# A change to a kernel

A Trainium2 kernel in raw Bass. Each change is traced through the code before it is run; then its result is given, and at the end why.

## The inputs

From the reference program:

~~~python
kernel_name = 'mk_gnn_preln_d4_gnn_r32_3507f9'
~~~

The reference program's inputs, by name, type and shape:

~~~text
x: float32 [3125, 256]
src: int32 [50000]
dst: int32 [50000]
edge_weight: float32 [50000]
edge_weight_n2: float32 [50000]
L0_gnn_W1: float32 [256, 512]
L0_gnn_b1: float32 [512]
L0_gnn_g1: float32 [512]
L0_gnn_bt1: float32 [512]
L0_gnn_W2: float32 [512, 256]
L0_gnn_b2: float32 [256]
L0_gnn_g2: float32 [256]
L0_gnn_bt2: float32 [256]
L0_gnn_eps_gin: float32 []
L1_gnn_gamma: float32 [256]
L1_gnn_beta: float32 [256]
L1_gnn_W_in: float32 [256, 256]
L1_gnn_b_in: float32 [256]
L1_gnn_W_out: float32 [256, 256]
L1_gnn_b_out: float32 [256]
L1_gnn_W_x2i: float32 [512, 512]
L1_gnn_b_x2i: float32 [512]
L1_gnn_W_h2h: float32 [256, 512]
L2_gnn_eps: float32 [1]
L2_gnn_W1: float32 [256, 256]
L2_gnn_b1: float32 [256]
L2_gnn_g1: float32 [256]
L2_gnn_be1: float32 [256]
L2_gnn_W2: float32 [256, 256]
L2_gnn_b2: float32 [256]
L2_gnn_g2: float32 [256]
L2_gnn_be2: float32 [256]
L3_gnn_W1: float32 [512, 512]
L3_gnn_b1: float32 [512]
L3_gnn_W2: float32 [512, 256]
L3_gnn_b2: float32 [256]
~~~

## The kernel

This version passes the check below. Parts that the changes do not touch are left out, as marked.

~~~python
import concourse.bass as bass
from concourse import mybir
from contextlib import ExitStack
P = 128
N = 3125
D = 256
E = 50000
EP = 125
EC = E // EP
NB = -(-N // P)
LAST = N - (NB - 1) * P
NP = NB * P
SP_IT = 5
CH_IT = 2 * SP_IT
ITERS = -(-(E + NB * (P - 1)) // (P * CH_IT))
CHUNKS = ITERS * CH_IT
SB = 5
assert CH_IT % SB == 0 and EP * EC == E
LEAD = 2
HID = 512
W = 448
NT = -(-N // W)
LN_EPS = 1e-5
SC = 10
SIT = EC // (2 * SC)
NORM_AT = 4
SPLIT = 5
RING = 5
PIT = SIT - NORM_AT
ROUNDS = EC // (PIT * RING)
COLS = ROUNDS * RING
FIELDS = 7
PARTS = FIELDS - 2
assert PIT * COLS == EC
MID = N // 2
PFS = 3
GROUP = 5
def rows(t):
    return LAST if t == NB - 1 else P
def width(n):
    return min(W, N - n * W)
def cols(n):
    return slice(n * W, n * W + width(n))
def gnn_kernel(nc, a, out):
    f32, bf16, f16, i32 = mybir.dt.float32, mybir.dt.bfloat16, mybir.dt.float16, mybir.dt.int32
    ALU, ACT, AX = mybir.AluOpType, mybir.ActivationFunctionType, mybir.AxisListType
    ds = bass.ds
    table = nc.dram_tensor("table", [N, D], f32).ap()
    qtable = nc.dram_tensor("qtable", [N, HID], f32).ap()
    xpark = nc.dram_tensor("xpark", [N, D], f32).ap()
    degrow = nc.dram_tensor("degrow", [1, N], f32).ap()
    recs_dram = [nc.dram_tensor(f"recs_{k}", [P * CHUNKS, 4], f32).ap() for k in range(SPLIT)]
    ctx = ExitStack()
    with ctx:
        def sb(name, shape, dt):
            return ctx.enter_context(nc.sbuf_tensor(name, shape, dt))
        def sem(name):
            return ctx.enter_context(nc.semaphore(name))
        def sems(name, n):
            return [sem(f"{name}{k}") for k in range(n)]
        x = sb("x", [P, NB * D], f32)
        xt = x[:, :].rearrange("p (t f) -> p t f", t=NB)
        TTm = sb("TT", [P, 2 * N], f32)
        TT = TTm[:, :].rearrange("p (k n) -> p k n", k=2)
        acc = sb("acc", [P, 2 * 3 * NP], f32)
        sums = [acc[:, o * 3 * NP:(o + 1) * 3 * NP].rearrange("p (k n) -> p k n", k=3) for o in range(2)]
        Hm = sb("H", [P, 4 * NP + 260], f32)
        H = Hm[:, 0:4 * NP].rearrange("p (k n) -> p k n", k=4)
        Tm = Hm[:, 0:NB * D].rearrange("p (t f) -> p t f", t=NB)
# ... lines 70 to 76 left out
        W1e = Hm[:, w0:w0 + 2048].rearrange("p (k n) -> p k n", k=4)
        recs = [sb(f"rec{o}", [P, CHUNKS, 4], f32) for o in range(2)]
        Wm = sb("Wm", [P, 2048], f32)
        W1a = Wm[:, 0:1024].rearrange("p (k n) -> p k n", k=2)
        W2a = Wm[:, 1024:2048].rearrange("p (k n) -> p k n", k=4)
        W1c = Wm[:, 0:512].rearrange("p (k n) -> p k n", k=2)
        W2c = Wm[:, 512:1024].rearrange("p (k n) -> p k n", k=2)
        W2e = Wm[:, 1024:2048].rearrange("p (k n) -> p k n", k=4)
        b1bc = Wm[:, 0:HID]
        oh = sb("oh", [P, CH_IT, P], f32)
        iota1 = sb("iota1", [P, P], f32)
        ident = sb("ident", [P, P], f32)
        identb = sb("identb", [P, P], bf16)
        ones = sb("ones", [P, P], f32)
        stg_idx = sb("stg_idx", [P, CH_IT], i32)
        stg_lw = sb("stg_lw", [P, CH_IT, 3], f32)
        blk_tabs = sb("blk_tabs", [64, CHUNKS], i32)
        blk_tab = [blk_tabs[32 * o:32 * o + 1, :] for o in range(2)]
        vec = sb("vec", [P, 48], f32)
        lnst = sb("lnst", [P, GROUP, 6], f32)
        lnmv = sb("lnmv", [P, NB, 2], f32)
        lnr = sb("lnr", [P, NB], f32)
        lnb = sb("lnb", [P, NB], f32)
        bst = sb("bst", [P, 4, NT, 6], f32)
        bmv = sb("bmv", [P, 4, 2], f32)
        bA = sb("bA", [P, 4], f32)
        bC = sb("bC", [P, 4], f32)
        epst = sb("epst", [P, 1], f32)
        mask = acc[0:EP, 0:NB * EC // 2].bitcast(bf16).rearrange("p (b c) -> p b c", b=NB)
        run0 = NB * EC // 2
        run = acc[0:EP, run0:run0 + NB * EC].rearrange("p (b c) -> p b c", b=NB)
        key_i = [Hm[0:EP, 0:EC].bitcast(i32), Hm[0:EP, EC:2 * EC].bitcast(i32)]
        wts = [Hm[0:EP, 2 * EC:3 * EC], Hm[0:EP, 3 * EC:4 * EC]]
        ti = Hm[0:EP, 4 * EC:5 * EC].bitcast(i32)
# ... lines 111 to 151 left out
        AB, GT = quad[0:2], quad[2:4]
        U = sums[0]
        PT = acc[:, 0:NB * 3 * HID // 2].bitcast(bf16).rearrange("p (b r f) -> p b r f", b=NB, r=3)
# ... lines 155 to 158 left out
        QS = 5
# ... lines 160 to 162 left out
        deg = TT[:, 0, :]
        rdeg = TT[:, 1, :]
# ... lines 165 to 173 left out
        NVEC = len(VCOL) + 2
        def v(name, k=None):
            o, n = VCOL[name]
            return vec[:, o:o + n] if k is None else vec[:, o + k:o + k + 1]
        ps = [ctx.enter_context(nc.psum_tensor(f"ps{b}", [P, 512], f32)) for b in range(8)]
        flip_bank = ps[SB + 2][:, 0:P].bitcast(bf16).rearrange("p (c n) -> p c n", n=P)
        def spread_bank(c):
            return ps[SB + c % 2][:, :]
        def sum_bank(c):
            return ps[c % SB][:, :]
        CONSTS = 13
        edges_loaded = sem("edges_loaded")
# ... lines 186 to 212 left out
        bn_var = sem("bn_var")
        bn_std = sem("bn_std")
        bn_ready = sem("bn_ready")
        act_ready = sem("act_ready")
        staged = sem("staged")
        landed = sems("landed", SP_IT)
        hot = sem("hot")
        summed = sem("summed")
        added = sem("added")
        sums_clear = sem("sums_clear")
        last_clear = sem("last_clear")
        z_ready = sem("z_ready")
        scaled = sem("scaled")
        u_ready = sem("u_ready")
        deg_stored = sem("deg_stored")
        deg_loaded = sem("deg_loaded")
        parked = sem("parked")
        unparked = sem("unparked")
        q_stored = sems("q_stored", QS)
        wdiff = sem("wdiff")
        p_sum = sem("p_sum")
        p_hi = sem("p_hi")
        p_ready = sem("p_ready")
        flipped = sem("flipped")
        flip_copied = sem("flip_copied")
        spread = sem("spread")
        joined = sem("joined")
        relued = sem("relued")
        out_stored = sem("out_stored")
        fills = [0] * 8
        jobs = {}
        def plan(stage, count, banks=range(8)):
            banks = list(banks)
            jobs[stage] = []
            for k in range(count):
                b = banks[k % len(banks)]
                fills[b] += 1
                jobs[stage].append((b, fills[b]))
        TG = [(g, min(4, NB - 4 * g)) for g in range(-(-NB // 4))]
        for o in range(2):
            plan(f"count{o}", 1, [6 + o])
        plan("T0", 2 * len(TG), range(PARTS, 8))
        plan("up0", 4 * NT)
        plan("down0", 2 * NT)
        plan("back0", NB)
        plan("T1", 2 * len(TG))
        jobs["ab1"], jobs["gates1"] = [], []
        banks = iter(range(16 * NT))
        def plan_more(stage):
            for _ in range(4):
                b = next(banks) % 8
                fills[b] += 1
                jobs[stage].append((b, fills[b]))
        plan_more("ab1")
        for n in range(NT):
            if n + 1 < NT:
                plan_more("ab1")
            plan_more("gates1")
        plan("back1", NB)
        plan("T2", 2 * len(TG))
        plan("up2", 2 * NT)
        plan("down2", 2 * NT)
        plan("back2", NB)
        plan("T3", 2 * len(TG))
        plan("q3", NB)
        plan("p3", NB)
        plan("down3", 2 * NT)
        plan("back3", NB)
        def wait_filled(eng, stage, k):
            b, c = jobs[stage][k]
            eng.wait_ge(filled[b], c)
            return ps[b]
        def wait_emptied(eng, stage, k):
            b, c = jobs[stage][k]
            eng.wait_ge(emptied[b], c)
        def bank(stage, k):
            return jobs[stage][k][0]
        def block_starts(eng, o, row, first, count):
            at = row * CH_IT + first
            return nc.values_load_multi_w_load_instructions(
                blk_tab[o][:, ds(at, count)], engines=[eng], min_val=0, max_val=(NB - 1) * P,
                skip_runtime_bounds_check_because="a count of blocks times their nodes")[1]
        def iterations(eng, n, body, between=None):
            with eng.Fori(n * ITERS, (n + 1) * ITERS - 1) as i:
                body(i, False)
            if between is not None:
                between()
            body((n + 1) * ITERS - 1, True)
        def ahead(i, j, d, last):
            if j + d < SP_IT:
                return i, j + d
            return None if last else (i + 1, j + d - SP_IT)
        PASSES = [(0, None, 0), (0, 1, 0), (1, 2, 1), (1, 1, 0), (0, None, 0)]
        ORDER = ["count1", "count0", "T0", "up0", "down0", "back0", "T1", "ab1", "gates1", "back1", "T2", "up2",
                 "down2", "back2", "T3", "q3", "p3", "down3", "back3"]
        block = ctx.enter_context(nc.Block())
        @block.sync
        def _(sp):
            def edge_view(name):
                return a[name].rearrange("(p c) -> p c", p=EP)
            sp.dma_start(key_i[0], edge_view("dst")).then_inc(edges_loaded, 16)
            sp.dma_start(key_i[1], edge_view("src")).then_inc(edges_loaded, 16)
# ... lines 315 to 317 left out
            def tiles(dram):
                return (dram[0:nfull * P, :].rearrange("(t p) f -> p t f", p=P), dram[nfull * P:N, :])
            main, tail = tiles(a["x"])
            sp.dma_start(xt[:, 0:nfull, :], main).then_inc(x_loaded, 16)
# ... lines 322 to 325 left out
            sp.dma_start(vec[:, eps_col[0]:eps_col[0] + 1],
                         a["L0_gnn_eps_gin"].to_broadcast([P, 1])).then_inc(vec_loaded, 16)
            sp.dma_start(vec[:, eps_col[2]:eps_col[2] + 1],
                         a["L2_gnn_eps"].to_broadcast([P, 1])).then_inc(vec_loaded, 16)
            def weight(dst, name, s):
                sp.dma_start(dst, a[name].rearrange("(k p) n -> p k n", p=P)).then_inc(s, 16)
# ... lines 332 to 336 left out
            def store_table(layer):
                for gidx in range(NB // GROUP):
                    sp.wait_ge(normed, layer * NB + (gidx + 1) * GROUP)
                    t0, t1 = gidx * GROUP, (gidx + 1) * GROUP
                    full = min(t1, nfull)
                    sp.dma_start(table[t0 * P:full * P, :].rearrange("(t p) f -> p t f", p=P),
                                 Tm[:, t0:full, :]).then_inc(tab_written, 16)
                sp.dma_start(table[nfull * P:N, :], Tm[0:LAST, nfull, :]).then_inc(tab_written, 16)
            store_table(0)
            for k in range(SPLIT):
                sp.wait_ge(sc_done[k], 16 * (EC // SPLIT))
                sp.dma_start(recs[1][:, :, :] if k == 0 else part[k - 1],
                             recs_dram[k].rearrange("(p c) r -> p c r", p=P)).then_inc(rec_loaded, 16)
            sp.wait_ge(added, CHUNKS + SB)
            sp.dma_start(degrow, sums[0][0:1, 2, 0:N]).then_inc(deg_stored, 16)
            b, c = jobs["down0"][-1]
            sp.wait_ge(filled[b], c)
            weight(W1c, "L2_gnn_W1", w_loaded[2])
            weight(W2c, "L2_gnn_W2", w_loaded[2])
            weight(W2e, "L3_gnn_W2", w_loaded[3])
            weight(Win, "L1_gnn_W_in", w_loaded[1])
            weight(Wout, "L1_gnn_W_out", w_loaded[1])
            weight(Wx2i, "L1_gnn_W_x2i", w_loaded[1])
            weight(Wh2h, "L1_gnn_W_h2h", w_loaded[1])
            store_table(1)
            store_table(2)
            b, c = jobs["gates1"][-1]
            sp.wait_ge(filled[b], c)
            weight(W1e, "L3_gnn_W1", w_loaded[3])
            b, c = jobs["down2"][-1]
            sp.wait_ge(filled[b], c)
            sp.dma_start(b1bc, a["L3_gnn_b1"].rearrange("(o n) -> o n", o=1).to_broadcast([P, HID])).then_inc(b1_loaded, 16)
            sp.wait_ge(normed, 4 * NB)
            main, tail = tiles(xpark)
            sp.dma_start(main, xt[:, 0:nfull, :]).then_inc(parked, 16)
            sp.dma_start(tail, xt[0:LAST, nfull, :]).then_inc(parked, 16)
            for t in range(NB):
                wait_emptied(sp, "q3", t)
                sp.dma_start(qtable[t * P:t * P + rows(t), :], qst[0:rows(t), t % QS, :]).then_inc(q_stored[t % QS], 16)
            b, c = jobs["p3"][-1]
            sp.wait_ge(filled[b], c)
            sp.wait_ge(deg_stored, 16)
            sp.dma_start(deg, degrow.to_broadcast([P, N])).then_inc(deg_loaded, 16)
            sp.wait_ge(parked, 32)
            sp.wait_ge(summed, 5 * CHUNKS + CH_IT)
            sp.dma_start(xt[:, 0:nfull, :], main).then_inc(unparked, 16)
            sp.dma_start(xt[0:LAST, nfull, :], tail).then_inc(unparked, 16)
            for gidx in range(NB // GROUP):
                for t in range(gidx * GROUP, (gidx + 1) * GROUP):
                    wait_emptied(sp, "back3", t)
                t0, t1 = gidx * GROUP, (gidx + 1) * GROUP
                full = min(t1, nfull)
                sp.dma_start(out[t0 * P:full * P, :].rearrange("(t p) f -> p t f", p=P),
                             xt[:, t0:full, :]).then_inc(out_stored, 16)
            sp.dma_start(out[nfull * P:N, :], xt[0:LAST, nfull, :]).then_inc(out_stored, 16)
            sp.wait_ge(out_stored, 16 * (NB // GROUP + 1))
        @block.gpsimd
        def _(pool):
            nc.gpsimd.memset(zeros, 0.0).then_inc(consts, 1)
# ... lines 396 to 416 left out
            def scatter_stage(i):
                for q in range(2):
                    pool.wait_ge(sc_staged[q], i + 1)
                    pool.sem_inc(stages_begun, 1)
                    for k in range(SC):
                        s = q * SC + k
                        if not isinstance(i, int) or s >= SPLIT:
                            pool.wait_ge(sc_done[k % SPLIT], 16 * (2 * q + k // SPLIT) + i * (32 * SC // SPLIT))
                            pool.sem_inc(stages_begun, 1)
                        pool.indirect_dma_start(
                            out=recs_dram[k % SPLIT],
                            out_offset=bass.IndirectOffsetOnAxis(ap=sst_idx[:, s:s + 1], axis=0),
                            in_=sst_rec[:, s, :], in_offset=None).then_inc(sc_done[k % SPLIT], 16)
            def gathers(n, src, dst):
                with pool.Fori(n * ITERS, (n + 1) * ITERS) as i:
                    for j in range(SP_IT):
                        pool.wait_ge(staged, i * SP_IT + j + 1)
                        pool.sem_inc(stages_begun, 1)
                        for c in (2 * j, 2 * j + 1):
                            pool.indirect_dma_start(
                                out=dst[:, c, :], out_offset=None, in_=src,
                                in_offset=bass.IndirectOffsetOnAxis(ap=stg_idx[:, c:c + 1], axis=0)
                            ).then_inc(landed[j], 16)
            def table_ready(layer):
                pool.wait_ge(tab_written, 16 * (NB // GROUP + 1) * (layer + 1))
            def clear(which):
                nc.gpsimd.memset(acc[:, which * 3 * NP:(which + 1) * 3 * NP], 0.0).then_inc(sums_clear, 1)
            def all_filled(st):
                b, c = jobs[st][-1]
                pool.wait_ge(filled[b], c)
# ... lines 447 to 455 left out
            for k in range(SPLIT - 1):
                nc.gpsimd.tensor_tensor(recs[1][:, :, :], recs[1][:, :, :], part[k], ALU.add).then_inc(merged, 1)
                pool.wait_ge(merged, k + 1)
            clear(1)
            all_filled("back0")
            pool.wait_ge(deg_stored, 16)
            clear(0)
            table_ready(1)
# ... lines 464 to 476 left out
        def _(act):
            def stage_half(i, q):
                uses = 2 * SC // SPLIT
                if not isinstance(i, int):
                    for k in range(SPLIT):
                        act.wait_ge(sc_done[k], i * (16 * uses) + (0 if q else -8 * uses))
                c0 = i * (2 * SC) + q * SC
                nc.scalar.copy(sst_idx[:, q * SC:(q + 1) * SC], slot[:, ds(c0, SC)])
                nc.scalar.copy(sst_rec[:, q * SC:(q + 1) * SC, :], erec[:, ds(c0, SC), :]).then_inc(sc_staged[q], 1)
            def stage_scatter(first, end):
                with act.Fori(first, end) as i:
                    for q in range(2):
                        stage_half(i, q)
            def weigh(n, m, c):
                act.wait_ge(lo_made, n + 1)
                for k in range(1, 4):
                    last = nc.scalar.activation(val_ring[:, c, k, :], lo_ring[:, c, :], ACT.Copy,
                                                scale=held[:, m, c, 3 + k:4 + k])
                last.then_inc(weighed, 1)
            def deviations(n, t0, m):
                act.wait_ge(ln_ready, n)
                nc.scalar.activation(lnr[:, t0:t0 + m], lnmv[:, t0:t0 + m, 1], ACT.Sqrt,
                                     bias=epst[:, 0:1], scale=1.0).then_inc(std_ready, 1)
            def norm_blocks(n, t0, m):
                act.wait_ge(ln_ready, n)
                for t in range(t0, t0 + m):
                    r = rows(t)
                    nc.scalar.activation(Tm[0:r, t, :], xt[0:r, t, :], ACT.Relu, bias=lnb[0:r, t:t + 1],
                                         scale=lnr[0:r, t:t + 1]).then_inc(normed, 1)
            def norm_rows(layer):
                for g in range(NB // GROUP):
                    n = (layer - 1) * (NB // GROUP) + g + 1
                    deviations(2 * n + 1, g * GROUP, GROUP)
                    norm_blocks(2 * n + 2, g * GROUP, GROUP)
            def take_transposes(layer):
                st = f"T{layer}"
                for g in range(len(TG)):
                    src = wait_filled(act, st, 2 * g)
                    n = min(512, N - 512 * g)
                    nc.scalar.copy(TT[:, 0, 512 * g:512 * g + n], src[:, 0:n]).then_inc(emptied[bank(st, 2 * g)], 1)
            def stage_pair(i, n, j):
                act.wait_ge(summed, i * CH_IT + 2 * j + 2)
                c0 = (i - n * ITERS) * CH_IT + 2 * j
                o = PASSES[n][0]
                nc.scalar.copy(stg_lw[:, 2 * j:2 * j + 2, :], recs[o][:, ds(c0, 2), 1:4])
                nc.scalar.copy(stg_idx[:, 2 * j:2 * j + 2], recs[o][:, ds(c0, 2), 0]).then_inc(staged, 1)
            def stage_pass(n):
                if PASSES[n][0] == 1:
                    act.wait_ge(merged, SPLIT - 1)
                with act.Fori(n * ITERS, (n + 1) * ITERS) as i:
                    for j in range(SP_IT):
                        stage_pair(i, n, j)
            def take_products(st, bias, dst, nf):
                for n in range(NT):
                    for f in range(nf):
                        src = wait_filled(act, st, n * nf + f)
                        nc.scalar.activation(dst[:, f, cols(n)], src[:, 0:width(n)], ACT.Identity, bias=v(bias, f),
                                             scale=1.0).then_inc(emptied[bank(st, n * nf + f)], 1)
            def bn_deviation(k, nf):
                act.wait_ge(bn_var, k)
                nc.scalar.activation(bA[:, 0:nf], bmv[:, 0:nf, 1], ACT.Sqrt, bias=epst[:, 0:1],
                                     scale=1.0).then_inc(bn_std, 1)
                act.wait_ge(bn_ready, k)
            def scale_tiles(dst, nf, func):
                for n in range(NT):
                    for f in range(nf):
                        nc.scalar.activation(dst[:, f, cols(n)], dst[:, f, cols(n)], func, bias=bC[:, f:f + 1],
                                             scale=bA[:, f:f + 1]).then_inc(act_ready, 1)
            act.sem_inc(flip_copied, 1)
            act.wait_ge(order_ready, 1)
# ... lines 547 to 579 left out
            for n in range(NT):
                if n >= 2:
                    act.wait_ge(u_ready, n - 1)
                for f in range(4):
                    src = wait_filled(act, "gates1", n * 4 + f)
# ... lines 585 to 598 left out
            for t in range(NB):
                src = wait_filled(act, "q3", t)
                if t >= QS:
                    act.wait_ge(q_stored[t % QS], 16 * (t // QS))
                nc.scalar.copy(qst[0:rows(t), t % QS, :], src[0:rows(t), :]).then_inc(
                    emptied[bank("q3", t)], 1)
            def p_part(t, part3):
                nc.scalar.copy(PT[0:rows(t), t, part3, :], pf[t % PFS][0:rows(t), :]).then_inc(p_hi, 1)
            for t in range(NB + 1):
                if t < NB:
# ... lines 609 to 615 left out
            def flips(i, j):
                l = i - 4 * ITERS
                act.wait_ge(flipped, l * SP_IT + j + 1)
                act.wait_ge(spread, l * CH_IT + 2 * j + 2)
                nc.scalar.copy(ohT[:, 2 * j:2 * j + 2, :], flip_bank).then_inc(flip_copied, 1)
            def relus(i, j):
                for c in (2 * j, 2 * j + 1):
                    act.wait_ge(joined, (i - 4 * ITERS) * CH_IT + c + 3)
                    nc.scalar.activation(hbuf[:, c, :], hbuf[:, c, :], ACT.Relu).then_inc(relued, 1)
# ... lines 625 to 628 left out
            relus(4 * ITERS, 0)
            def body4(i, last):
                for j in range(SP_IT):
                    for d, do in ((4, lambda i, j: stage_pair(i, 4, j)), (2, flips), (1, relus)):
                        if (nxt := ahead(i, j, d, last)) is not None:
                            do(*nxt)
            iterations(act, 4, body4)
        @block.vector
        def _(dve):
            nstep = [0]
            def link(ins):
                nstep[0] += 1
                ins.then_inc(vstep, 1)
                dve.wait_ge(vstep, nstep[0])
            V = nc.vector
            def sort(o):
# ... lines 645 to 670 left out
                V.tensor_tensor(tot[0:EP, 1:NB], ends[0:EP, 1:NB], ends[0:EP, 0:NB - 1],
                                ALU.subtract).then_inc(totals_ready, 1)
                cnt = wait_filled(dve, f"count{o}", 0)
                link(V.tensor_scalar(srti[:, :], cnt[:, 32:32 + NB], float(P - 1), None, ALU.add))
                link(V.tensor_scalar(srti[:, :], srti[:, :], 7, 7, ALU.arith_shift_right, ALU.logical_shift_left))
# ... lines 676 to 678 left out
                link(V.tensor_tensor(off[e], bend[e], padded[e], ALU.subtract))
                V.tensor_tensor(off[e], off[e], cnt[e, 0:NB], ALU.add).then_inc(emptied[bank(f"count{o}", 0)], 1)
                wait_emptied(dve, f"count{o}", 0)
                link(V.tensor_tensor(off[e], off[e], ends[e], ALU.subtract))
                link(V.scalar_tensor_tensor(off[e], off[e], -1.0, tot[e], ALU.add, ALU.add))
# ... lines 684 to 699 left out
                dve.wait_ge(order_ready, 2 - o)
            def ln_stats(g, back=None):
                stats = []
                for t in range(g * GROUP, (g + 1) * GROUP + 2):
                    if back is not None and t < (g + 1) * GROUP:
                        add_back(back, t)
                    if g * GROUP <= t - 1 < (g + 1) * GROUP:
                        r = rows(t - 1)
                        if back is not None:
                            wait_emptied(dve, back, t - 1)
                        V.bn_stats(lnst[0:r, (t - 1) % GROUP, :], xt[0:r, t - 1, :]).then_inc(vstep, 1)
                        nstep[0] += 1
# ... lines 712 to 717 left out
            def ln_scale(n, sl):
                dve.wait_ge(std_ready, n)
                dve.wait_ge(ln_ready, 2 * n - 1)
                link(V.reciprocal(lnr[:, sl], lnr[:, sl]))
                V.scalar_tensor_tensor(lnb[:, sl], lnmv[:, sl, 0], -1.0, lnr[:, sl], ALU.mult,
                                       ALU.mult).then_inc(ln_ready, 1)
            def layer_norm(layer, back):
                for g in range(NB // GROUP):
                    ln_stats(g, back).then_inc(ln_ready, 1)
                    ln_scale((layer - 1) * (NB // GROUP) + g + 2, slice(g * GROUP, (g + 1) * GROUP))
            def add_back(st, t):
                r = rows(t)
                src = wait_filled(dve, st, t)
                V.tensor_tensor(xt[0:r, t, :], xt[0:r, t, :], src[0:r, 0:D], ALU.add).then_inc(
                    emptied[bank(st, t)], 1)
            def take_transposes(layer):
                st = f"T{layer}"
                for g in range(len(TG)):
                    src = wait_filled(dve, st, 2 * g + 1)
                    n = min(512, N - 512 * g)
                    V.tensor_copy(TT[:, 1, 512 * g:512 * g + n], src[:, 0:n]).then_inc(emptied[bank(st, 2 * g + 1)], 1)
                wait_emptied(dve, st, 2 * len(TG) - 2)
                wait_emptied(dve, st, 2 * len(TG) - 1)
            def make_hot(i, j, wcol):
                dve.wait_ge(staged, i * SP_IT + j + 1)
                for c in (2 * j, 2 * j + 1):
                    if wcol is None:
                        last = V.tensor_scalar(oh[:, c, :], iota1[:, :], stg_lw[:, c, 0:1], None, ALU.is_equal)
                    else:
                        last = V.tensor_scalar(oh[:, c, :], iota1[:, :], stg_lw[:, c, 0:1], stg_lw[:, c, wcol:wcol + 1],
                                               ALU.is_equal, ALU.mult)
                last.then_inc(hot, 1)
            def add_chunk(i, c, dst, block0, slots):
                dve.wait_ge(summed, i * CH_IT + c + 1 + CH_IT)
                dve.wait_ge(added, i * CH_IT + c + SB)
                at = dst[:, 0:slots, ds(block0, P)]
                src = sum_bank(c)[:, 0:slots * P].rearrange("p (k n) -> p k n", k=slots)
                V.tensor_tensor(at, at, src, ALU.add).then_inc(added, 1)
            def sum_pass(n):
                o, wcol, d = PASSES[n]
                def body(i, last):
                    first = block_starts(mybir.EngineType.DVE, o, i - n * ITERS, 0, CH_IT)
                    for j in range(SP_IT):
                        if (nxt := ahead(i, j, LEAD, last)) is not None:
                            make_hot(*nxt, wcol)
                        for c in (2 * j, 2 * j + 1):
                            add_chunk(i, c, sums[d], first[c], 3)
                for j in range(LEAD):
                    make_hot(n * ITERS, j, wcol)
                iterations(dve, n, body)
                dve.wait_ge(added, (n + 1) * CHUNKS + SB)
            def gin_input(col):
                for n in range(NT):
                    for k in range(2):
                        V.scalar_tensor_tensor(sums[0][:, k, cols(n)], TT[:, k, cols(n)], vec[:, col:col + 1],
                                               sums[0][:, k, cols(n)], ALU.mult, ALU.add).then_inc(z_ready, 1)
            def bn_scale(k, nf, gamma, beta):
                for f in range(nf):
                    last = V.bn_aggr(bmv[:, f, :], bst[:, f, :, :].rearrange("p n s -> p (n s)"))
                last.then_inc(bn_var, 1)
                dve.wait_ge(bn_std, k)
                dve.wait_ge(bn_var, k)
                link(V.reciprocal(bA[:, 0:nf], bA[:, 0:nf]))
                link(V.tensor_tensor(bA[:, 0:nf], bA[:, 0:nf], v(gamma), ALU.mult))
                link(V.tensor_tensor(bC[:, 0:nf], bmv[:, 0:nf, 0], bA[:, 0:nf], ALU.mult))
                V.tensor_tensor(bC[:, 0:nf], v(beta), bC[:, 0:nf], ALU.subtract).then_inc(bn_ready, 1)
            def stats_of(st, src, nf):
                last = None
                for n in range(NT):
                    for f in range(nf):
                        wait_emptied(dve, st, n * nf + f)
                        last = V.bn_stats(bst[:, f, n, :], src[:, f, cols(n)])
                link(last)
            def place_edges():
# ... lines 792 to 806 left out
            def take_order():
                dve.wait_ge(placed, 1)
                p = [ps[k][:, 0:CHUNKS] for k in range(PARTS)]
                V.tensor_scalar(recs[0][:, :, 0], p[0], float(MID), None, ALU.add)
                V.tensor_copy(recs[0][:, :, 1], p[1])
                link(V.tensor_copy(recs[0][:, :, 2], p[2]))
                link(V.tensor_tensor(recs[0][:, :, 2], recs[0][:, :, 2], p[3], ALU.add))
                V.tensor_tensor(recs[0][:, :, 2], recs[0][:, :, 2], p[4], ALU.add).then_inc(rec0_ready, 1)
            dve.sem_inc(added, SB)
            dve.sem_inc(joined, 2)
# ... lines 817 to 827 left out
            ln_scale(1, slice(0, NB))
            V.memset(recs[0][:, :, 3], 0.0)
            place_edges()
            take_order()
            dve.wait_ge(vec_loaded, 16 * NVEC)
            V.tensor_scalar(vec[:, eps_col[0]:eps_col[0] + 1], vec[:, eps_col[0]:eps_col[0] + 1], 1.0, None, ALU.add)
            link(V.tensor_scalar(vec[:, eps_col[2]:eps_col[2] + 1], vec[:, eps_col[2]:eps_col[2] + 1], 1.0, None,
                                 ALU.add))
            dve.wait_ge(sc_staged[1], SIT)
            take_transposes(0)
            dve.wait_ge(sums_clear, 1)
            for k in range(SPLIT):
                dve.wait_ge(sc_done[k], 16 * (EC // SPLIT))
            sum_pass(0)
            gin_input(eps_col[0])
            stats_of("up0", H, 4)
            bn_scale(1, 4, "L0_gnn_g1", "L0_gnn_bt1")
            for n in range(NT):
                for f in range(2):
                    k = n * 2 + f
                    src = wait_filled(dve, "down0", k)
                    V.scalar_tensor_tensor(U[:, f, cols(n)], src[:, 0:width(n)], v("L0_gnn_b2", f), TT[:, f, cols(n)],
                                           ALU.add, ALU.add).then_inc(emptied[bank("down0", k)], 1)
            stats_of("down0", U, 2)
            bn_scale(2, 2, "L0_gnn_g2", "L0_gnn_bt2")
            layer_norm(1, "back0")
            take_transposes(1)
            for n in range(NT):
                for f in range(2):
                    last = V.bn_stats(bst[:, f, n, :], TT[:, f, cols(n)])
            link(last)
            bn_scale(3, 2, "L1_gnn_gamma", "L1_gnn_beta")
# ... lines 860 to 862 left out
            def finish(n):
                w, q = width(n), n % 2
                wait_emptied(dve, "gates1", 4 * n + 3)
                t = AB[q][:, 0:2, 0:w]
                link(V.tensor_tensor(t, TT[:, :, cols(n)], GT[q][:, 2:4, 0:w], ALU.subtract))
                link(V.tensor_tensor(t, t, GT[q][:, 0:2, 0:w], ALU.mult))
                V.tensor_tensor(U[:, 0:2, cols(n)], t, GT[q][:, 2:4, 0:w], ALU.add).then_inc(u_ready, 1)
            def linear_in(n):
                if n >= 2:
                    dve.wait_ge(u_ready, n - 1)
                for q in range(2):
                    for f in range(2):
                        src = wait_filled(dve, "ab1", 4 * n + 2 * q + f)
                        V.scalar_tensor_tensor(AB[n % 2][:, 2 * q + f, 0:width(n)], sums[q][:, 2, cols(n)],
                                               v("L1_gnn_b_out" if q else "L1_gnn_b_in", f), src[:, 0:width(n)],
                                               ALU.mult, ALU.add).then_inc(emptied[bank("ab1", 4 * n + 2 * q + f)], 1)
            def shift(n):
                for q in range(2):
                    for k in range(2):
                        if n == 0:
                            dve.wait_ge(scaled, 2 * q + k + 1)
                        V.scalar_tensor_tensor(sums[q][:, k, cols(n)], sums[q][:, 2, cols(n)], bC[:, k:k + 1],
                                               sums[q][:, k, cols(n)], ALU.mult, ALU.add).then_inc(z_ready, 1)
            shift(0)
            for n in range(NT):
# ... lines 888 to 908 left out
            def p_written(t, part3):
                return max(1, 2 * t) if part3 == 0 else min(2 * t + 3, 2 * NB)
            for t in range(NB + 2):
                if t < NB:
                    r = rows(t)
                    src = wait_filled(dve, "p3", t)
                    if t >= PFS:
                        dve.wait_ge(p_ready, t - PFS + 1)
                    V.tensor_tensor(pf[t % PFS][0:r, :], src[0:r, :], b1bc[0:r, :],
                                    ALU.add).then_inc(emptied[bank("p3", t)], 1)
                if 1 <= t <= NB:
                    r, p = rows(t - 1), pf[(t - 1) % PFS]
                    dve.wait_ge(p_hi, p_written(t - 1, 0))
                    V.tensor_tensor(p[0:r, :], p[0:r, :], PT[0:r, t - 1, 0, :], ALU.subtract).then_inc(p_sum, 1)
                if t >= 2:
                    r, p = rows(t - 2), pf[(t - 2) % PFS]
                    dve.wait_ge(p_hi, p_written(t - 2, 1))
                    V.tensor_tensor(PT[0:r, t - 2, 2, :], p[0:r, :], PT[0:r, t - 2, 1, :],
# ... lines 927 to 932 left out
            def hots(i, j):
                make_hot(i, j, None)
            def join(i, j):
                dve.wait_ge(landed[j], 32 * i + 32)
                for c in (2 * j, 2 * j + 1):
                    dve.wait_ge(spread, (i - 4 * ITERS) * CH_IT + c + 1 + CH_IT)
                    V.tensor_tensor(hbuf[:, c, :], hbuf[:, c, :], spread_bank(c), ALU.add).then_inc(joined, 1)
            def add_hidden(i, j, start):
                for c in (2 * j, 2 * j + 1):
                    add_chunk(i, c, H, start[c], 4)
            hots(4 * ITERS, 0)
            hots(4 * ITERS, 1)
            join(4 * ITERS, 0)
            def body4(i, last):
                first = block_starts(mybir.EngineType.DVE, 0, i - 4 * ITERS, 0, CH_IT)
                for j in range(SP_IT):
                    if (nxt := ahead(i, j, 2, last)) is not None:
                        hots(*nxt)
                    if j >= 1:
                        add_hidden(i, j - 1, first)
                    if (nxt := ahead(i, j, 1, last)) is not None:
                        join(*nxt)
                add_hidden(i, SP_IT - 1, first)
            def degrees():
                dve.wait_ge(deg_loaded, 16)
                link(V.tensor_scalar(rdeg, deg, 1e-8, None, ALU.add))
                link(V.reciprocal(rdeg, rdeg))
            iterations(dve, 4, body4, degrees)
            dve.wait_ge(added, 5 * CHUNKS + SB)
            for n in range(NT):
                for f in range(2):
                    k = n * 2 + f
                    src = wait_filled(dve, "down3", k)
                    b, c = jobs["down3"][k]
                    V.scalar_tensor_tensor(U[:, f, cols(n)], deg[:, cols(n)], v("L3_gnn_b2", f), src[:, 0:width(n)],
                                           ALU.mult, ALU.add).then_inc(emptied[b], 1)
                    dve.wait_ge(emptied[b], c)
                    V.tensor_tensor(U[:, f, cols(n)], U[:, f, cols(n)], rdeg[:, cols(n)], ALU.mult).then_inc(u_ready, 1)
            dve.wait_ge(unparked, 32)
            for t in range(NB):
                add_back("back3", t)
        @block.tensor
        def _(pe):
            mm = nc.tensor.matmul
            def take_bank(st, k):
                b, c = jobs[st][k]
                if c > 1:
                    pe.wait_ge(emptied[b], c - 1)
                return ps[b]
            def done(ins, st, k):
                ins.then_inc(filled[bank(st, k)], 1)
            def counts(o, turn):
                pe.wait_ge(totals_ready, turn)
                dst = take_bank(f"count{o}", 0)
                tot = srt[0:EP, 1, :]
                mm(dst[0:EP, 0:NB], tri, tot, start=True, stop=True)
                done(mm(dst[:, 32:32 + NB], ones[0:EP, :], tot, start=True, stop=True), f"count{o}", 0)
            def transposes(layer):
                st = f"T{layer}"
                for g, (g0_, m) in enumerate(TG):
                    pe.wait_ge(normed, layer * NB + 4 * g + m)
                    for k in range(2):
                        dst = take_bank(st, 2 * g + k)
                        for t in range(4 * g, 4 * g + m):
                            r = rows(t)
                            o = (t - 4 * g) * P
                            last = nc.tensor.transpose(dst[:, o:o + r], Tm[0:r, t, k * P:(k + 1) * P],
                                                       ident[0:r, 0:r])
                        done(last, st, 2 * g + k)
            def back(st, ready, count):
                for t in range(NB):
                    r = rows(t)
                    pe.wait_ge(ready, count(min(NT - 1, (t * P + r - 1) // W)))
                    dst = take_bank(st, t)
                    for k in range(2):
                        last = nc.tensor.transpose(dst[0:r, k * P:(k + 1) * P], U[:, k, t * P:t * P + r],
                                                   ident[:, :])
                    done(last, st, t)
            def drained():
                for b in range(8):
                    if fills_at[0][b]:
                        pe.wait_ge(emptied[b], fills_at[0][b])
            fills_at = [[0] * 8]
            def before(stage):
                b0 = [0] * 8
                for name in ORDER[:ORDER.index(stage)]:
                    for b, c in jobs[name]:
                        b0[b] = max(b0[b], c)
                fills_at[0] = b0
                drained()
            def sum_pass(n):
                with pe.Fori(n * ITERS, (n + 1) * ITERS) as i:
                    for j in range(SP_IT):
                        pe.wait_ge(hot, i * SP_IT + j + 1)
                        pe.wait_ge(landed[j], 32 * i + 32)
                        for c in (2 * j, 2 * j + 1):
                            pe.wait_ge(added, i * CH_IT + c + 1)
                            for k in range(3):
                                lhs = rowsbuf[:, c, k * P:(k + 1) * P] if k < 2 else ones[:, :]
                                last = mm(sum_bank(c)[:, k * P:(k + 1) * P], lhs, oh[:, c, :], start=True, stop=True)
                            last.then_inc(summed, 1)
                pe.wait_ge(added, (n + 1) * CHUNKS + SB)
            def products(st, n, nf, terms, k0=0):
                for f in range(nf):
                    dst = take_bank(st, k0 + f)
                    for m, (w, src) in enumerate(terms):
                        last = mm(dst[:, 0:width(n)], w[:, f * P:(f + 1) * P], src, start=(m == 0),
                                  stop=(m == len(terms) - 1))
                    done(last, st, k0 + f)
            def up(st, w, nf, z0):
                for n in range(NT):
                    pe.wait_ge(z_ready, z0 + 2 * (n + 1))
                    products(st, n, nf, [(w[:, k, :], sums[0][:, k, cols(n)]) for k in range(2)], n * nf)
            def down(st, w, nk, a0):
                for n in range(NT):
                    if a0 is not None:
                        pe.wait_ge(act_ready, a0 + nk * (n + 1))
                    products(st, n, 2, [(w[:, k, :], H[:, k, cols(n)]) for k in range(nk)], n * 2)
            pe.sem_inc(summed, CH_IT)
            pe.sem_inc(spread, CH_IT)
            pe.sem_inc(used, RING)
            pe.wait_ge(consts, CONSTS)
            counts(1, 1)
            counts(0, 2)
            pe.wait_ge(order_ready, 2)
            for k in range(PARTS):
                mm(ps[k][:, 0:CHUNKS], zero16[:, 0:P], zero16, start=True, stop=False)
            with pe.Fori(0, PIT) as i:
                for k0 in range(COLS):
                    c = k0 % RING
                    pe.wait_ge(made, i * COLS + k0 + 2)
                    pe.wait_ge(weighed, i * COLS + k0 + 1)
# ... lines 1065 to 1075 left out
            up("up0", W1a, 4, 0)
            down("down0", W2a, 4, 0)
            back("back0", act_ready, lambda n: 4 * NT + 2 * (n + 1))
            transposes(1)
            before("ab1")
            sum_pass(1)
            sum_pass(2)
            pe.wait_ge(w_loaded[1], 64)
            pe.wait_ge(act_ready, 8 * NT)
            def linear_in(n):
                pe.wait_ge(z_ready, 2 * NT + 4 * (n + 1))
                if n >= 2:
                    pass
                for q, w in ((0, Win), (1, Wout)):
                    products("ab1", n, 2, [(w[:, k, :], sums[q][:, k, cols(n)]) for k in range(2)], 4 * n + 2 * q)
            linear_in(0)
            for n in range(NT):
                if n + 1 < NT:
                    linear_in(n + 1)
                for f in range(4):
                    b, c = jobs["ab1"][4 * n + f]
                    pe.wait_ge(emptied[b], c)
                products("gates1", n, 4, [(Wx2i[:, k, :], AB[n % 2][:, k, 0:width(n)]) for k in range(4)]
                         + [(Wh2h[:, k, :], TT[:, k, cols(n)]) for k in range(2)], 4 * n)
            back("back1", u_ready, lambda n: n + 1)
            transposes(2)
            before("up2")
# ... lines 1103 to 1111 left out
            for st, w in (("q3", 2), ("p3", 0)):
                if st == "p3":
                    pe.wait_ge(wdiff, 1)
                for t in range(NB):
                    r = rows(t)
                    dst = take_bank(st, t)
                    for k in range(2):
                        last = mm(dst[0:r, :], TT[:, k, t * P:t * P + r], W1e[:, w + k, :], start=(k == 0),
                                  stop=(k == 1))
                    done(last, st, t)
            before("down3")
            pe.wait_ge(p_ready, NB)
            def flip(i, j):
                l = i - 4 * ITERS
                pe.wait_ge(hot, i * SP_IT + j + 1)
                pe.wait_ge(flip_copied, l * SP_IT + j + 1)
                for c in range(2):
                    last = nc.tensor.transpose(flip_bank[:, c, :], ohb[:, 2 * j + c, :, 1], identb[:, :])
                last.then_inc(flipped, 1)
            def spread_pair(i, j, starts):
                l = i - 4 * ITERS
                pe.wait_ge(flip_copied, l * SP_IT + j + 2)
                for c in (2 * j, 2 * j + 1):
                    pe.wait_ge(joined, l * CH_IT + c + 1)
                    for part3 in range(3):
                        last = mm(spread_bank(c), ohT[:, c, :],
                                  PTf[:, ds(starts[c % 2] * (3 * HID // P) + part3 * HID, HID)], start=(part3 == 0),
                                  stop=(part3 == 2))
                    last.then_inc(spread, 1)
            def sum_hidden(i, j):
                l = i - 4 * ITERS
                pe.wait_ge(relued, l * CH_IT + 2 * j + 2)
                for c in (2 * j, 2 * j + 1):
                    pe.wait_ge(added, i * CH_IT + c + 1)
                    for k in range(4):
                        last = mm(sum_bank(c)[:, k * P:(k + 1) * P], hbuf[:, c, k * P:(k + 1) * P], oh[:, c, :],
                                  start=True, stop=True)
                    last.then_inc(summed, 1)
            PEE = mybir.EngineType.PE
            flip(4 * ITERS, 0)
            flip(4 * ITERS, 1)
            spread_pair(4 * ITERS, 0, block_starts(PEE, 0, 0, 0, 2))
            def body4(i, last):
                l = i - 4 * ITERS
                first = block_starts(PEE, 0, l, 2, CH_IT - 2)
                if not last:
                    first = (*first, *block_starts(PEE, 0, l + 1, 0, 2))
                for j in range(SP_IT):
                    if (nxt := ahead(i, j, 1, last)) is not None:
                        spread_pair(*nxt, first[2 * j:2 * j + 2])
                    if (nxt := ahead(i, j, 2, last)) is not None:
                        flip(*nxt)
                    sum_hidden(i, j)
            iterations(pe, 4, body4)
            pe.wait_ge(added, 5 * CHUNKS + SB)
            down("down3", W2e, 4, None)
            back("back3", u_ready, lambda n: NT + 2 * (n + 1))
_IN2D = {"L0_gnn_eps_gin": (1, 1), "L2_gnn_eps": (1, 1)}
_NAMES = ["x", "src", "dst", "edge_weight", "edge_weight_n2", "L0_gnn_W1", "L0_gnn_b1", "L0_gnn_g1", "L0_gnn_bt1",
          "L0_gnn_W2", "L0_gnn_b2", "L0_gnn_g2", "L0_gnn_bt2", "L0_gnn_eps_gin", "L1_gnn_gamma", "L1_gnn_beta",
          "L1_gnn_W_in", "L1_gnn_b_in", "L1_gnn_W_out", "L1_gnn_b_out", "L1_gnn_W_x2i", "L1_gnn_b_x2i",
          "L1_gnn_W_h2h", "L2_gnn_eps", "L2_gnn_W1", "L2_gnn_b1", "L2_gnn_g1", "L2_gnn_be1", "L2_gnn_W2", "L2_gnn_b2",
          "L2_gnn_g2", "L2_gnn_be2", "L3_gnn_W1", "L3_gnn_b1", "L3_gnn_W2", "L3_gnn_b2"]
def kernel(**inputs):
    import numpy as np
    import concourse.bacc as bacc
    from concourse import mybir as mb
    from concourse.bass_utils import run_bass_kernel_spmd
    nc = bacc.Bacc("TRN2", target_bir_lowering=False, num_devices=1)
    arrays, aps = {}, {}
    for name in _NAMES:
        arr = np.ascontiguousarray(inputs[name])
# ... lines 1184 to 1186 left out
        aps[name] = nc.dram_tensor(f"in_{name}", arr.shape, mb.dt.from_np(arr.dtype), kind="ExternalInput").ap()
    out = nc.dram_tensor("out_x", (N, D), mb.dt.float32, kind="ExternalOutput").ap()
    gnn_kernel(nc, aps, out)
    r = run_bass_kernel_spmd(nc, [arrays], core_ids=[0])
    return r.results[0]["out_x"]
~~~

## The check

Each version is built for the chip and then run in the instruction-level simulator with its race detector on. The run must end, and the outputs must be finite and agree with the reference within bounds. A version can fail by a data race, a semaphore race, a deadlock, NaN or inf, wrong values, a read of memory that it has not written, or a refusal by the build. The simulator fills memory that was never written with NaN and refuses most reads of bytes that still belong to an earlier tile.

## Change 1, to the kernel above

~~~diff
--- before.py
+++ after.py
@@ -41,6 +41,8 @@
     return min(W, N - n * W)
 def cols(n):
     return slice(n * W, n * W + width(n))
+def ended_by(n):
+    return [t for t in range(NB) if (t * P + rows(t) - 1) // W == n]
 def gnn_kernel(nc, a, out):
     f32, bf16, f16, i32 = mybir.dt.float32, mybir.dt.bfloat16, mybir.dt.float16, mybir.dt.int32
     ALU, ACT, AX = mybir.AluOpType, mybir.ActivationFunctionType, mybir.AxisListType
@@ -49,6 +51,7 @@
     qtable = nc.dram_tensor("qtable", [N, HID], f32).ap()
     xpark = nc.dram_tensor("xpark", [N, D], f32).ap()
     degrow = nc.dram_tensor("degrow", [1, N], f32).ap()
+    rdegrow = nc.dram_tensor("rdegrow", [1, N], f32).ap()
     recs_dram = [nc.dram_tensor(f"recs_{k}", [P * CHUNKS, 4], f32).ap() for k in range(SPLIT)]
     ctx = ExitStack()
     with ctx:
@@ -92,6 +95,7 @@
         stg_lw = sb("stg_lw", [P, CH_IT, 3], f32)
         blk_tabs = sb("blk_tabs", [64, CHUNKS], i32)
         blk_tab = [blk_tabs[32 * o:32 * o + 1, :] for o in range(2)]
+        rdeg_sq = sb("rdeg_sq", [EP, N // EP], f32)
         vec = sb("vec", [P, 48], f32)
         lnst = sb("lnst", [P, GROUP, 6], f32)
         lnmv = sb("lnmv", [P, NB, 2], f32)
@@ -225,6 +229,7 @@
         scaled = sem("scaled")
         u_ready = sem("u_ready")
         deg_stored = sem("deg_stored")
+        rdeg_ready = sem("rdeg_ready")
         deg_loaded = sem("deg_loaded")
         parked = sem("parked")
         unparked = sem("unparked")
@@ -276,8 +281,8 @@
         plan("T3", 2 * len(TG))
         plan("q3", NB)
         plan("p3", NB)
-        plan("down3", 2 * NT)
-        plan("back3", NB)
+        plan("down3", 2 * NT, range(6))
+        plan("back3", NB, (6, 7))
         def wait_filled(eng, stage, k):
             b, c = jobs[stage][k]
             eng.wait_ge(filled[b], c)
@@ -292,11 +297,9 @@
             return nc.values_load_multi_w_load_instructions(
                 blk_tab[o][:, ds(at, count)], engines=[eng], min_val=0, max_val=(NB - 1) * P,
                 skip_runtime_bounds_check_because="a count of blocks times their nodes")[1]
-        def iterations(eng, n, body, between=None):
+        def iterations(eng, n, body):
             with eng.Fori(n * ITERS, (n + 1) * ITERS - 1) as i:
                 body(i, False)
-            if between is not None:
-                between()
             body((n + 1) * ITERS - 1, True)
         def ahead(i, j, d, last):
             if j + d < SP_IT:
@@ -349,6 +352,8 @@
                              recs_dram[k].rearrange("(p c) r -> p c r", p=P)).then_inc(rec_loaded, 16)
             sp.wait_ge(added, CHUNKS + SB)
             sp.dma_start(degrow, sums[0][0:1, 2, 0:N]).then_inc(deg_stored, 16)
+            sp.wait_ge(deg_stored, 16)
+            sp.dma_start(rdeg_sq[:, :], degrow.rearrange("o (p c) -> (o p) c", p=EP)).then_inc(deg_loaded, 16)
             b, c = jobs["down0"][-1]
             sp.wait_ge(filled[b], c)
             weight(W1c, "L2_gnn_W1", w_loaded[2])
@@ -358,6 +363,8 @@
             weight(Wout, "L1_gnn_W_out", w_loaded[1])
             weight(Wx2i, "L1_gnn_W_x2i", w_loaded[1])
             weight(Wh2h, "L1_gnn_W_h2h", w_loaded[1])
+            sp.wait_ge(rdeg_ready, 2)
+            sp.dma_start(rdegrow.rearrange("o (p c) -> (o p) c", p=EP), rdeg_sq[:, :]).then_inc(deg_stored, 16)
             store_table(1)
             store_table(2)
             b, c = jobs["gates1"][-1]
@@ -375,8 +382,9 @@
                 sp.dma_start(qtable[t * P:t * P + rows(t), :], qst[0:rows(t), t % QS, :]).then_inc(q_stored[t % QS], 16)
             b, c = jobs["p3"][-1]
             sp.wait_ge(filled[b], c)
-            sp.wait_ge(deg_stored, 16)
+            sp.wait_ge(deg_stored, 32)
             sp.dma_start(deg, degrow.to_broadcast([P, N])).then_inc(deg_loaded, 16)
+            sp.dma_start(rdeg, rdegrow.to_broadcast([P, N])).then_inc(deg_loaded, 16)
             sp.wait_ge(parked, 32)
             sp.wait_ge(summed, 5 * CHUNKS + CH_IT)
             sp.dma_start(xt[:, 0:nfull, :], main).then_inc(unparked, 16)
@@ -840,6 +848,10 @@
                 dve.wait_ge(sc_done[k], 16 * (EC // SPLIT))
             sum_pass(0)
             gin_input(eps_col[0])
+            dve.wait_ge(deg_loaded, 16)
+            V.tensor_scalar(rdeg_sq[:, :], rdeg_sq[:, :], 1e-8, None, ALU.add).then_inc(rdeg_ready, 1)
+            dve.wait_ge(rdeg_ready, 1)
+            V.reciprocal(rdeg_sq[:, :], rdeg_sq[:, :]).then_inc(rdeg_ready, 1)
             stats_of("up0", H, 4)
             bn_scale(1, 4, "L0_gnn_g1", "L0_gnn_bt1")
             for n in range(NT):
@@ -953,12 +965,9 @@
                     if (nxt := ahead(i, j, 1, last)) is not None:
                         join(*nxt)
                 add_hidden(i, SP_IT - 1, first)
-            def degrees():
-                dve.wait_ge(deg_loaded, 16)
-                link(V.tensor_scalar(rdeg, deg, 1e-8, None, ALU.add))
-                link(V.reciprocal(rdeg, rdeg))
-            iterations(dve, 4, body4, degrees)
+            iterations(dve, 4, body4)
             dve.wait_ge(added, 5 * CHUNKS + SB)
+            dve.wait_ge(deg_loaded, 48)
             for n in range(NT):
                 for f in range(2):
                     k = n * 2 + f
@@ -968,8 +977,11 @@
                                            ALU.mult, ALU.add).then_inc(emptied[b], 1)
                     dve.wait_ge(emptied[b], c)
                     V.tensor_tensor(U[:, f, cols(n)], U[:, f, cols(n)], rdeg[:, cols(n)], ALU.mult).then_inc(u_ready, 1)
-            dve.wait_ge(unparked, 32)
-            for t in range(NB):
+                if n == 2:
+                    dve.wait_ge(unparked, 32)
+                for t in ended_by(n - 2):
+                    add_back("back3", t)
+            for t in ended_by(NT - 2) + ended_by(NT - 1):
                 add_back("back3", t)
         @block.tensor
         def _(pe):
@@ -999,8 +1011,8 @@
                             last = nc.tensor.transpose(dst[:, o:o + r], Tm[0:r, t, k * P:(k + 1) * P],
                                                        ident[0:r, 0:r])
                         done(last, st, 2 * g + k)
-            def back(st, ready, count):
-                for t in range(NB):
+            def back(st, ready, count, blocks=range(NB)):
+                for t in blocks:
                     r = rows(t)
                     pe.wait_ge(ready, count(min(NT - 1, (t * P + r - 1) // W)))
                     dst = take_bank(st, t)
@@ -1045,8 +1057,7 @@
                     products(st, n, nf, [(w[:, k, :], sums[0][:, k, cols(n)]) for k in range(2)], n * nf)
             def down(st, w, nk, a0):
                 for n in range(NT):
-                    if a0 is not None:
-                        pe.wait_ge(act_ready, a0 + nk * (n + 1))
+                    pe.wait_ge(act_ready, a0 + nk * (n + 1))
                     products(st, n, 2, [(w[:, k, :], H[:, k, cols(n)]) for k in range(nk)], n * 2)
             pe.sem_inc(summed, CH_IT)
             pe.sem_inc(spread, CH_IT)
@@ -1164,8 +1175,10 @@
                     sum_hidden(i, j)
             iterations(pe, 4, body4)
             pe.wait_ge(added, 5 * CHUNKS + SB)
-            down("down3", W2e, 4, None)
-            back("back3", u_ready, lambda n: NT + 2 * (n + 1))
+            for n in range(NT):
+                products("down3", n, 2, [(W2e[:, k, :], H[:, k, cols(n)]) for k in range(4)], n * 2)
+                back("back3", u_ready, lambda n: NT + 2 * (n + 1), ended_by(n - 1))
+            back("back3", u_ready, lambda n: NT + 2 * (n + 1), ended_by(NT - 1))
 _IN2D = {"L0_gnn_eps_gin": (1, 1), "L2_gnn_eps": (1, 1)}
 _NAMES = ["x", "src", "dst", "edge_weight", "edge_weight_n2", "L0_gnn_W1", "L0_gnn_b1", "L0_gnn_g1", "L0_gnn_bt1",
           "L0_gnn_W2", "L0_gnn_b2", "L0_gnn_g2", "L0_gnn_bt2", "L0_gnn_eps_gin", "L1_gnn_gamma", "L1_gnn_beta",
~~~

### Trace

1. The diff, in order.
 - `ended_by(n)`: lists the blocks whose last column lies in tile n.
 - `rdegrow`: new DRAM row. `rdeg_sq`: new SBUF [125, 25] f32. `rdeg_ready`: new semaphore.
 - `plan("down3", 2 * NT, range(6))` and `plan("back3", NB, (6, 7))`: banks 0..5 and banks 6, 7.
 - `iterations` loses `between`.
 - sync: waits for `deg_stored` 16, loads `rdeg_sq`; waits for `rdeg_ready` 2 and stores `rdegrow`; waits for `deg_stored` 32 and loads `deg` and `rdeg`.
 - vector: add and reciprocal on `rdeg_sq`; `degrees` removed; `deg_loaded` 48 waited; `add_back("back3", t)` moved into the down3 loop.
 - tensor: `back` takes `blocks`; `down` waits unconditionally; down3 products and back3 transposes interleaved.

2. Constants. N=3125 and W=448 give NT=7, since 6*448=2688 leaves 437 columns. NB=25, LAST=53. ITERS=ceil((50000+3175)/1280)=42, CHUNKS=420. `rdeg_sq` is 125 by 25 = 3125 elements, so the rearrangements of `degrow` and `rdegrow` fit exactly.

3. Space. The new tensor adds 100 bytes per partition. Printed allocations in bytes: x 25600, TT 25000, acc 76800, H 52240, recs 13440, Wm 8192, oh 5120, iota1/ident/ones 1536, identb 256, staging 160, blk_tabs 1680, and the small ones from vec to epst 1452. That is 211476, and 211576 with the addition. The Trainium skill's SBUF page gives about 208 KiB usable. The printed ones leave about 1,200 bytes. Part of the kernel is left out, so a full total cannot be formed, but nothing printed exceeds the limit.

4. Does `rdeg_sq` hold written bytes at the first read? sync stores `degrow`, then `sp.wait_ge(deg_stored, 16)` holds the load until that data has landed. The DMA page of the Trainium skill says only the full count means landed. vector waits for `deg_loaded` 16 before `V.tensor_scalar`. The reciprocal is behind `dve.wait_ge(rdeg_ready, 1)`, a real completion wait. The store to `rdegrow` is behind `rdeg_ready` 2. All bytes have their writer first.

5. Can other increments meet these waits? `deg_loaded` gets its second and third 16 only after sync has passed `rdeg_ready` 2, which follows the vector wait for 16. The later wait is for 48, the full sum of three DMAs, so mixed partial counts cannot satisfy it. On `deg_stored` the second DMA is issued after sync saw the first 16, so pool's wait for 16 keeps its meaning, and 32 requires both. No ambiguous count.

6. Does sync's new wait close a cycle in layer 0? vector reaches the `rdeg_sq` work right after `gin_input`; it needs only the sync load, which follows `added` CHUNKS+SB = 425, already reached at the end of `sum_pass(0)`. sync asks for `rdeg_ready` 2 after `down0` is filled, which is later on the vector side. `store_table(1)` comes after that and is not needed earlier. No cycle here.

7. Does the early `rdeg` DMA hit live data in `TT[:, 1, :]`? It is issued after the last `p3` job is filled. The tensor engine page says matmuls complete in program order, so the q3 and p3 reads of TT are over. The removed `degrees` wrote the same range before the last iteration, whose body is the same code as the others. `dve.wait_ge(deg_loaded, 48)` stands before the products by `rdeg`. Closed for the printed users.

8. Do banks 5, 6, 7 become free after the edge pass? `spread_bank` is banks 5 and 6, and `flip_bank` is bank 7. vector's last `join` precedes its last `add_hidden`, whose `added` increment tensor awaits with 5*CHUNKS+SB. Tensor's last `spread_pair` waited for `flip_copied`, so the scalar copy out of bank 7 is done. The reuse is ordered.

9. Bank 6 counts, for `take_bank`. count0 gives 1; T0 (14 jobs over banks 5, 6, 7) gives 5, total 6; up0 9; down0 10; back0 13; T1 14; ab1 and gates1 (56 jobs) 21; back1 24; T2 25; up2 26; down2 27; back2 30; T3 31; q3 34; p3 37. down3 no longer touches it. back3 then has t=0 at (6, 38), t=1 on bank 7, t=2 at (6, 39), t=3 on bank 7. `before("down3")` is met with `emptied[6]` at 37.

10. `ended_by` by hand. t=0 ends at column 127, t=1 at 255, t=2 at 383, t=3 at 511. So `ended_by(0)` = [0, 1, 2]. Blocks 3..5 end at 511, 639, 767 and block 6 at 895, so `ended_by(1)` = [3, 4, 5, 6]. For the last, t=24 ends at 3124, in tile 6. `ended_by(-1)` and `ended_by(-2)` are empty.

11. Tensor, first trips. n=0: down3 jobs 0 and 1 in banks 0 and 1, then an empty `back`. n=1: jobs 2 and 3 in banks 2 and 3, then `back` over [0, 1, 2], waiting for `u_ready` NT+2*(0+1)=9. Vector's n=0 pair supplies it after the seven increments of `finish`. t=0 fills bank 6 (38) and t=1 fills bank 7. t=2 calls `take_bank` with c=39, so `pe.wait_ge(emptied[b], c - 1)` asks `emptied[6]` for 38.

12. Who takes `emptied[6]` from 37 to 38? Only `add_back("back3", 0)` on vector. It runs in `for t in ended_by(n - 2)` at n=2, after both f passes. At n=0 and n=1 that loop is empty. At n=2 vector first does `wait_filled(dve, "down3", 4)`, bank 4. Tensor issues job 4 only in its own n=2 trip, which stands after the blocked `back` of n=1.

13. Can another increment release it? scalar has no back3 or down3 job, and down3 is emptied only on banks 0..5. Could tensor run job 4 past the wait? Its stream is in order, and the only reordering the Trainium skill gives is LDWEIGHTS pulled ahead; a MATMUL stays behind. Could a surplus on `emptied[6]` exist in an unseen line? The count is used as exact occupancy in all earlier stages, and `wait_emptied` reads it as exact. None is shown.

14. The cycle: tensor t=2 waits for vector's emptying of t=0; vector waits for down3 job 4; job 4 is queued behind tensor t=2. sync meanwhile waits for `emptied` of back3. The other trips have the same shape: `ended_by(1)` has four blocks against two banks. The last `back` is not reached.

15. Weighing. The new degree path is ordered throughout, and its riskiest access, the DMA into `TT[:, 1, :]`, is closed by the `p3` fill wait. The down3/back3 interleaving is a cycle met on every schedule: three transposed blocks need two banks before the vector engine may release the first. The forecast is a hang at the third block of back3, before any output is stored.

Verdict before the run: it deadlocks (chance of passing: 3 in 100).

### Result

The version deadlocked.

~~~text
DeadlockException: Deadlock detected!
simulate(): machine quiescent with 44 timeline(s) still parked — deadlock:
  core 0 I-211: parked on SemWait { wait: SyncWait { sync_type: semaphore, id: 144, ant_name: Some("emptied6"), wait_mode: sem_ge_imm, wait_value: Some(38), wait_reg: None }, receive_overhead_ns: 0 }
  core 0 I-5555: parked on SemWait { wait: SyncWait { sync_type: semaphore, id: 134, ant_name: Some("filled4"), wait_mode: sem_ge_imm, wait_value: Some(38), wait_reg: None }, receive_overhead_ns: 7 }
  core 0 I-8407: parked on SemWait { wait: SyncWait { sync_type: semaphore, id: 144, ant_name: Some("emptied6"), wait_mode: sem_ge_imm, wait_value: Some(38), wait_reg: None }, receive_overhead_ns: 29 }
[cut]
~~~

## Trying a fix

Steps 11 to 14 found this: `emptied6` at 38 is what tensor's third back3 block (and sync's first store) awaits, and `filled4` at 38 is vector's wait for down3 job 4. The message is cut there. back3 needs four banks, `ended_by`'s largest group.

~~~diff
--- before.py
+++ after.py
@@ -282,6 +282,6 @@
         plan("q3", NB)
         plan("p3", NB)
-        plan("down3", 2 * NT, range(6))
-        plan("back3", NB, (6, 7))
+        plan("down3", 2 * NT, range(4))
+        plan("back3", NB, range(4, 8))
         def wait_filled(eng, stage, k):
             b, c = jobs[stage][k]
~~~

The `ended_by` groups hold 3, 4, 3, 4, 3, 4, 4 blocks. With four banks, a block waits only for one of an earlier group, which vector releases after down3 products that tensor has already issued. With four banks, down3 job k waits for job k - 4, read two trips earlier, so that adds no cycle. Bank counts follow from `plan`. The remaining risk is a hidden fault in the output phase or the left-out aliases of `TT`; it looks small. Chance of passing: 90 in 100.

The patched version passed the check.

The run confirms the repair in the simulator; the patched version was not run on a chip. The patch cures the fault and keeps the two-trip lag of `add_back`. It gives up two of down3's banks, so job k now waits for job k - 4 instead of k - 6. "back3 needs four banks" holds only with that lag: draining `ended_by(n - 1)` in vector's trip n, with `unparked` awaited at n=1, would also break the cycle.

## Why change 1 failed

The deciding rule is in the code: a bank's refill waits for its last emptying, and the consumer must reach that emptying without needing later work from the producer. Before the change, tensor issued all of down3 before any of back3, so vector could finish its down3 reads and then drain back3. A chip would hang too: the Trainium skill's TensorE page keeps MATMULs in program order, and its page on hangs lists unsatisfiable semaphore waits as a cause.

The trace in hindsight. The forecast of a hang at the third block of back3 was right, and steps 11 and 12 decided it. Step 13 left open an unseen surplus on `emptied[6]`; the parked wait for 38 settles that there was none sufficient. Step 14 goes too far with "The other trips have the same shape": that holds for n=2 to n=5 only. At n=0 there is no block, and the blocks of n=6, `ended_by(5)`, are drained after vector's loop, when no down3 job is left for tensor to issue. Steps 3, 6, 7 and 8 rested partly on left-out lines, for space, early ordering and other users of TT and the banks. The patched version keeps the new degree path and the interleaving, and only redivides the banks, so its pass answers the doubts on early ordering and other users for the simulator only.

To carry over. When two engines' loops are interleaved over a small set of PSUM banks, find for each refill the release that it waits for. Check that the consumer reaches that release without waiting for anything the producer issues after the refill. Comparing the fills of one trip with the banks is not enough: with a longer lag of the consumer, unreleased fills of earlier trips hold banks too.
